# A change to a kernel

A Trainium2 kernel in raw Bass. Each change is traced through the code before it is run; then its result is given, and at the end why.

## The inputs

From the reference program:

~~~python
kernel_name = 'mk_seq_postln_d1_jaxref_r8_88af9b'
_drawn_inputs = setup_inputs
def setup_inputs(seed: int=0):
    np.random.seed(seed)
    _w = jnp.asarray
    def _L0_attn_setup():
        import jax, jax.numpy as jnp
        import numpy as np
        N_HEADS = 16
        MODEL_DIM = 128
        INPUT_DIM = 128
        HEAD_DIM = MODEL_DIM // N_HEADS
        key = jax.random.key(seed)
        k_x, k_wq, k_bq, k_wo, k_bo = jax.random.split(key, 5)
        B, S = (2, 256)
        x = jax.random.normal(k_x, (B, S, INPUT_DIM), dtype=jnp.float32)
        lim1 = 1.0 / np.sqrt(INPUT_DIM)
        w_qkv = jax.random.uniform(k_wq, (INPUT_DIM, 3 * MODEL_DIM), minval=-lim1, maxval=lim1, dtype=jnp.float32)
        b_qkv = jax.random.uniform(k_bq, (3 * MODEL_DIM,), minval=-lim1, maxval=lim1, dtype=jnp.float32)
        lim2 = 1.0 / np.sqrt(MODEL_DIM)
        w_out = jax.random.uniform(k_wo, (MODEL_DIM, MODEL_DIM), minval=-lim2, maxval=lim2, dtype=jnp.float32)
        b_out = jax.random.uniform(k_bo, (MODEL_DIM,), minval=-lim2, maxval=lim2, dtype=jnp.float32)
        return {'x': x, 'w_qkv': w_qkv, 'b_qkv': b_qkv, 'w_out': w_out, 'b_out': b_out}
    _L0_attn_in = _L0_attn_setup()
    def _L0_ffn_setup():
        import jax, jax.numpy as jnp
        import numpy as np
        D_MODEL, FF_DIM = (128, 256)
        N_SHARED, N_ROUTED, TOP_K = (1, 8, 2)
        BATCH, SEQ = (2, 256)
        key = jax.random.key(seed)
        ks = jax.random.split(key, 8)
        init = lambda k, shape: jax.random.normal(k, shape, jnp.float32) * 0.02
        x = jax.random.normal(ks[0], (BATCH, SEQ, D_MODEL), jnp.float32)
        Wg = init(ks[1], (D_MODEL, N_ROUTED))
        Ws1 = init(ks[2], (D_MODEL, FF_DIM))
        Ws3 = init(ks[3], (D_MODEL, FF_DIM))
        Ws2 = init(ks[4], (FF_DIM, D_MODEL))
        We1 = init(ks[5], (N_ROUTED, D_MODEL, FF_DIM))
        We3 = init(ks[6], (N_ROUTED, D_MODEL, FF_DIM))
        We2 = init(ks[7], (N_ROUTED, FF_DIM, D_MODEL))
        return {'x': x, 'Wg': Wg, 'Ws1': Ws1, 'Ws3': Ws3, 'Ws2': Ws2, 'We1': We1, 'We3': We3, 'We2': We2}
    _L0_ffn_in = _L0_ffn_setup()
    _d = {'L0_attn_x': _L0_attn_in['x'], 'L0_attn_w_qkv': _L0_attn_in['w_qkv'], 'L0_attn_b_qkv': _L0_attn_in['b_qkv'], 'L0_attn_w_out': _L0_attn_in['w_out'], 'L0_attn_b_out': _L0_attn_in['b_out'], 'L0_ffn_Wg': _L0_ffn_in['Wg'], 'L0_ffn_Ws1': _L0_ffn_in['Ws1'], 'L0_ffn_Ws3': _L0_ffn_in['Ws3'], 'L0_ffn_Ws2': _L0_ffn_in['Ws2'], 'L0_ffn_We1': _L0_ffn_in['We1'], 'L0_ffn_We3': _L0_ffn_in['We3'], 'L0_ffn_We2': _L0_ffn_in['We2']}
    _x0 = _d['L0_attn_x']
    _d['L0_attn_x'] = jax.random.normal(jax.random.fold_in(jax.random.key(seed), 1), (8, 512, 128), dtype=_x0.dtype)
    del _x0
    return _d
def setup_inputs(seed=0):
    import zlib
    import numpy as np
    out = dict(_drawn_inputs(seed))
    spreads = {}
    factors = {'L0_attn_w_qkv': 3.569,
     'L0_attn_b_qkv': 6.055,
     'L0_attn_w_out': 3.353,
     'L0_ffn_Wg': 8.0,
     'L0_ffn_Ws1': 8.0,
     'L0_ffn_Ws3': 8.0,
     'L0_ffn_Ws2': 8.0,
     'L0_ffn_We1': 8.0,
     'L0_ffn_We3': 8.0,
     'L0_ffn_We2': 8.0}
    for name, (base, spread) in spreads.items():
        noise = np.random.default_rng([zlib.crc32(name.encode()), seed]).standard_normal(out[name].shape)
        drawn = base * np.exp(spread * noise) if base else spread * noise
        out[name] = jnp.asarray(drawn.astype(out[name].dtype))
    for name, factor in factors.items():
        out[name] = (out[name] * factor).astype(out[name].dtype)
    return out
~~~

## The kernel

This version passes the check below. Parts that the changes do not touch are left out, as marked.

~~~python
from collections import namedtuple
from contextlib import ExitStack
import concourse.bass as bass
from concourse import mybir
F32 = mybir.dt.float32
F32R = mybir.dt.float32r
BF16 = mybir.dt.bfloat16
I32 = mybir.dt.int32
ALU = mybir.AluOpType
ACT = mybir.ActivationFunctionType
AX = mybir.AxisListType
P = 128
EPS = 1e-5
TOP_K = 2
class Jobs:
    def __init__(self, batches):
        self.quads = 4 * batches
        self.batches = batches
# ... lines 19 to 26 left out
        self.period = self.index["mT", 12] - self.index["mT", 8]
    def at(self, b, i, at):
        inner = not isinstance(b, int)
        s = 4 * b + i if not inner else 8
# ... lines 31 to 47 stand in the diff
        if at == 7 and i == 1 and (inner or 1 <= b <= self.batches):
            kinds.append("oT")
        return kinds
    def number(self, kind, b, i):
        if isinstance(b, int):
            return self.index[kind, 4 * b + i]
        return b * self.period + (self.index[kind, 8 + i] - 2 * self.period)
def layer(nc, x, w_qkv, b_qkv, w_out, b_out, wg, ws1, ws3, ws2, we1, we3, we2, out):
    B, S, D = x.shape
    E, _, F = we1.shape
    NC = 16
    HD = D // NC
    NCH = S // P
# ... lines 61 to 63 left out
    KR = 6 * HD
    KM = KR + 2
    HALF = P // 2
# ... lines 67 to 70 left out
    ROW = D + 2
# ... lines 72 to 74 left out
    jobs = Jobs(B)
# ... lines 76 to 79 left out
    with ctx:
        def sb(name, shape, dt=F32):
            return ctx.enter_context(nc.sbuf_tensor(name, shape, dt))
        def psum(name, shape):
            return ctx.enter_context(nc.psum_tensor(name, shape, F32))
        def sem(name):
            return ctx.enter_context(nc.semaphore(name))
# ... lines 87 to 105 left out
        ident = sb("ident", [P, P])
# ... lines 107 to 110 left out
        qkr = sb("qkr", [P, 2, 4, 32])
        parts = sb("parts", [P, 4, 6, 32], BF16)
# ... lines 113 to 119 stand in the diff
        pv_sb = sb("pv_sb", [P, 512])
        rden = sb("rden", [P, NCH, 4])
        vals = sb("vals", [P, NCH, 4, 4, HD])
        valsT = sb("valsT", [P, 512])
        xres = sb("xres", [P, NCH, D])
        res = sb("res", [P, NCH, D])
        stats = sb("stats", [P, NCH, 6])
# ... lines 127 to 132 stand in the diff
        rows = sb("rows", [P, NCH, TOP_K, ROW])
        ids_i = sb("ids_i", [P, NCH, TOP_K], I32)
# ... lines 135 to 137 left out
        tmp = sb("tmp", [P, NCH, E])
        hot = sb("hot", [P, TOP_K, NCH, E])
        both = sb("both", [P, NCH, E])
# ... lines 141 to 156 stand in the diff
        sel = sb("sel", [P, TOP_K, NCH, E])
        slot = sb("slot", [P, TOP_K, NCH])
        slot_i = sb("slot_i", [P, TOP_K, NCH], I32)
        all_ends = sb("all_ends", [P, B, E])
# ... lines 161 to 167 stand in the diff
        scoreB = psum("scoreB", [P, 2, 512])
        pvp = psum("pvp", [P, 512])
        shared = psum("shared", [P, 512])
# ... lines 171 to 176 left out
        cleared = sem("cleared")
        ones_set = sem("ones_set")
# ... lines 179 to 181 left out
        job_ready = sem("job_ready")
        job_read = sem("job_read")
# ... lines 184 to 186 left out
        stack_loaded = [sem("stack_loaded0"), sem("stack_loaded1")]
# ... lines 188 to 193 stand in the diff
        exp_done = sem("exp_done")
# ... lines 195 to 202 left out
        rstd_done = sem("rstd_done")
        x1_done = sem("x1_done")
        x1_stored = sem("x1_stored")
# ... lines 206 to 221 stand in the diff
            eng.wait_ge(s, value)
            if not isinstance(value, int) and eng.engine in ALONE:
                eng.sem_inc(passed, 1)
        def head_b(at):
            return at // 2 ^ 1
        def has(b, i, ahead):
            return not isinstance(b, int) or 0 <= 4 * b + i + ahead < QUADS
        def finishing(b):
            return not isinstance(b, int) or 1 <= b <= B
        def routing(b):
            return not isinstance(b, int) or 2 <= b <= B
# ... lines 233 to 240 left out
        def choose(dve, b, at):
            def done(n):
                dve.wait_ge(route_step, ROUTE_STEPS * b + n)
            def per_tile(ap):
                return ap[:, :, None].broadcast_to([P, NCH, E])
            experts = iota_e[:, None, :].broadcast_to([P, NCH, E])
            if at == 0:
# ... lines 248 to 255 stand in the diff
            elif at == 2:
                done(4)
                dve.scalar_tensor_tensor(tmp[:], tmp[:], float(E), experts, ALU.mult, ALU.add) \
                   .then_inc(route_step, 1)
                done(5)
                dve.tensor_reduce(pick[:], tmp[:], AX.X, ALU.min).then_inc(route_step, 1)
# ... lines 262 to 266 left out
            elif at == 4:
                done(8)
                dve.tensor_reduce(top[:, 1, :], g2[:], AX.X, ALU.max).then_inc(route_step, 1)
                done(9)
                dve.tensor_tensor(tmp[:], g2[:], per_tile(top[:, 1, :]), ALU.is_lt).then_inc(route_step, 1)
            elif at == 5:
                done(10)
                dve.scalar_tensor_tensor(tmp[:], tmp[:], float(E), experts, ALU.mult, ALU.add) \
# ... lines 275 to 373 stand in the diff
            for j in range(TOP_K):
                pool.tensor_copy(rows[:, :, j, 0:D], x1[:]).then_inc(rows_done, 1)
            need(pool, ids_done, b)
            pool.tensor_copy(rows[:, :, :, D].bitcast(I32), ids_i[:]).then_inc(rows_done, 1)
# ... lines 378 to 392 stand in the diff
            if kind == "xT":
                pe.wait_ge(x_loaded[i % 2], 16 * (2 * b + 2 + i // 2 + 1))
                ins = pe.transpose(shared[:, 0:P], xin[:, i % 2, :], ident[:])
            elif kind == "qkv":
# ... lines 397 to 399 left out
                if has(b, i, 4):
                    pe.matmul(shared[:, 0:P], wq[:], xT[:, i, :], start=True, stop=True)
                    ins = pe.matmul(shared[:, P:2 * P], wk[:], xT[:, i, :], start=True, stop=True)
                if has(b, i, 1):
                    for h in range(4):
                        for low in range(4):
                            ins = pe.matmul(shared[32 * low:32 * low + 32, 2 * P + 32 * h:2 * P + 32 * h + 32],
                                            xT[:, (i + 1) % 4, 32 * h:32 * h + 32],
# ... lines 408 to 415 stand in the diff
                    ins = pe.transpose(shared[:, c * P:(c + 1) * P], pv_sb[:, c * P:(c + 1) * P], ident[:])
            elif kind == "oT":
                for c in range(NCH):
                    ins = pe.transpose(shared[:, c * P:(c + 1) * P],
                                       vals[:, c].rearrange("p g h d -> p (g h d)"), ident[:])
            elif kind == "proj":
                pe.wait_ge(w_loaded, 16 * 7)
                for c in range(NCH):
                    ins = pe.matmul(shared[:, c * P:(c + 1) * P], valsT[:, c * P:(c + 1) * P], w_o[:],
                                    start=True, stop=True)
            elif kind == "x1T":
                pe.wait_ge(x1_done, b)
                for c in range(NCH):
                    ins = pe.transpose(shared[:, c * P:(c + 1) * P], x1[:, c, :], ident[:])
            elif kind == "counts":
                pe.wait_ge(route_step, ROUTE_STEPS * (b - 2) + CHOSEN)
                ins = count_rows(pe, shared)
            elif kind == "gate":
                for c in range(NCH):
                    ins = pe.matmul(shared[:, c * E:(c + 1) * E], x1T[:, c * P:(c + 1) * P], w_g[:],
                                    start=True, stop=True)
            ins.then_inc(job_ready, 1)
        def act_job(act, kind, b, i):
# ... lines 439 to 442 left out
            elif kind == "qkv":
                if has(b, i, 4):
# ... lines 445 to 447 left out
                    for k in range(2):
                        last = act.activation(qk32[:, k].rearrange("p h t -> p (h t)"), shared[:, k * P:(k + 1) * P],
                                              ACT.Identity, bias=bq[:, k:k + 1])
                if has(b, i, 1):
                    need(act, v_ready, q + 1)
# ... lines 453 to 458 stand in the diff
                act.activation(x1T[:], shared[:], ACT.Copy).then_inc(job_read, 1)
            elif kind == "gate":
                need(act, route_step, ROUTE_STEPS * (b - 2) + 1)
                act.activation(ge[:].rearrange("p t e -> p (t e)"), shared[:, 0:NCH * E], ACT.Exp,
                               scale=-1.0).then_inc(job_read, 1)
        def dve_job(dve, kind, b, i):
            q = 4 * b + i
            dve.wait_ge(job_ready, jobs.number(kind, b, i) + 1)
            if kind == "valsT":
                bank = shared[:].rearrange("p (q h c) -> p q h c", q=NCH, h=4)
                dve.wait_ge(job_read, jobs.number(kind, b, i))
                dve.reciprocal(rden[:], bank[:, :, :, HD]).then_inc(rden_done, 1)
                dve.wait_ge(rden_done, q - 1)
                if i == 2:
                    if not isinstance(b, int) or b >= 1:
                        dve.wait_ge(job_ready, jobs.number("oT", b, 1) + 1)
# ... lines 475 to 486 stand in the diff
                dve.tensor_tensor(res[:], shared[:].rearrange("p (q d) -> p q d", d=D), xres[:], ALU.add) \
                   .then_inc(job_read, 1)
# ... lines 489 to 518 stand in the diff
                sp.dma_start(x1_perm[b - 1, low], x1[32 * low:32 * low + 32]).then_inc(x1_stored, 16)
# ... lines 520 to 549 left out
        def attention_sync(sp):
# ... lines 551 to 580 left out
            def stage(b, i):
# ... lines 582 to 589 left out
                                 parts[:].rearrange("p h s t -> p (h s) t")).then_inc(parts_stored, 16)
# ... lines 591 to 597 stand in the diff
                    if has(b, i, -1):
                        need(sp, b_ready, 16 * q)
                    st = (i + 3) % 4
                    if isinstance(b, int) and n < 4:
                        sp.wait_ge(ones_set, n + 1)
# ... lines 603 to 625 left out
        def attention_gpsimd(pool):
# ... lines 627 to 636 left out
            def columns_of_blanks():
                pool.wait_ge(cleared, CLEARS)
                pool.memset(v[:, :, :, :, HD:HD + 1], 1.0).then_inc(blank_done, 1)
                pool.memset(blank[:, D:D + 1].bitcast(I32), 2 * TOP_K * TILES * P).then_inc(blank_done, 1)
            def clear_slots(n):
                pool.wait_ge(blank_done, 2)
                pool.dma_start(slots_dram[n * 8 * P:(n + 1) * 8 * P, :].rearrange("(p r) d -> p r d", p=P),
                               blank[:, None, :].broadcast_to([P, 8, ROW])).then_inc(scattered, 16)
# ... lines 645 to 655 stand in the diff
                    need(pool, parts_stored, 16 * n)
                    need(pool, split_done, n)
                    high, mid, low = parts[:, :, 0::5], parts[:, :, 1:5:3], parts[:, :, 2:4]
# ... lines 659 to 661 left out
                    pool.tensor_tensor(rest, full, high, ALU.subtract).then_inc(split_step, 1)
# ... lines 663 to 665 left out
                    pool.tensor_tensor(low, rest, mid, ALU.subtract).then_inc(split_done, 1)
                if isinstance(b, int) and q == -4:
                    columns_of_blanks()
                if has(b, i, 1):
                    need(pool, job_read, jobs.number("qkv", b, i) + 1)
                    need(pool, pv_done, q)
                    pool.wait_ge(w_loaded, 16 * 7)
                    pool.tensor_tensor(v[:, (i + 1) % 2, :, :, 0:HD], v_raw[:],
# ... lines 674 to 679 stand in the diff
                    need(pool, xr_loaded, 64 * b)
                    pool.tensor_tensor(xres[:], xres[:], b_o[:, None, :].broadcast_to([P, NCH, D]), ALU.add) \
                        .then_inc(xres_done, 1)
                if isinstance(b, int) and -1 <= q < SLOTS // 8 - 1:
# ... lines 684 to 686 left out
                if isinstance(b, int) and b == 1 and i == 3:
                    pool.wait_ge(scattered, CLEARED)
# ... lines 689 to 705 stand in the diff
            act.activation(wk[:].rearrange("p (d c) -> p c d", d=HD), w_raw[:, :, 1, :], ACT.Copy).then_inc(wk_done, 1)
            def stage(b, i):
                q = 4 * b + i
                if has(b, i, -2):
                    act.wait_ge(pv_done, q - 1)
                    if has(b, i, -3):
                        bb, ii = (b, i - 1) if i else (b - 1, 3)
                        act.wait_ge(job_ready, jobs.number("valsT", bb, ii) + 1)
                    act.activation(pv_sb[:], pvp[:], ACT.Copy).then_inc(pv_copied, 1)
                for j in range(4):
                    for u in range(2):
                        for c in range(2):
                            if has(b, i, 0):
                                act.wait_ge(b_ready, 16 * q + 4 * j + 2 * u + c + 1)
                                if j == 0 and u == 0 and c == 0:
                                    need(act, pv_done, q - 1)
# ... lines 722 to 728 stand in the diff
            act.wait_ge(pv_done, QUADS)
            act.wait_ge(job_ready, jobs.number("valsT", B, 0) + 1)
            act.activation(pv_sb[:], pvp[:], ACT.Copy).then_inc(pv_copied, 1)
        def attention_vector(dve):
# ... lines 733 to 738 left out
            def stage(b, i):
                q = 4 * b + i
# ... lines 741 to 781 stand in the diff
            pe.wait_ge(setup, 2)
            def stage(b, i):
# ... lines 784 to 786 left out
                def score_a(at, c):
                    if has(b, i, 2):
# ... lines 789 to 792 left out
                        ins = pe.matmul(scoreA[:, at % 2, c], qs[row:row + KR, st, j // 2, qc * P:(qc + 1) * P],
# ... lines 794 to 858 left out
        fmr = lb([4])
# ... lines 860 to 868 stand in the diff
        y2_rows = y2_dram[1:1 + TOP_K * TILES * P, :].rearrange("(b p c j) d -> b p (c j d)", p=P, c=NCH, j=TOP_K)
# ... lines 870 to 873 left out
        counts_read = sem("counts_read")
# ... lines 875 to 925 left out
        def moe_gpsimd(pool):
            pool.wait_ge(pv_done, QUADS)
            pool.iota(block_no_i[:], pattern=[[0, 1]], base=0, channel_multiplier=1).then_inc(late_const, 1)
            pool.memset(turn[:], 1.0).then_inc(late_const, 1)
# ... lines 930 to 938 stand in the diff
                need(pool, norm_done, 4 * n)
                pool.tensor_tensor(frs[:], fve[:], half[:], ALU.pow).then_inc(frs_done, 1)
                need(pool, frs_done, n + 1)
                pool.tensor_tensor(fmr[:], fneg[:], frs[:], ALU.mult).then_inc(fmr_done, 1)
# ... lines 943 to 956 left out
        def moe_sync(sp):
# ... lines 958 to 966 left out
            def block(g, r):
# ... lines 968 to 971 left out
                if exists(k, r):
                    at = NBUF * g.odd + r
                    sp.dma_start(eb[:, at, :], slots_dram[bass.ds(n * P, P), :]).then_inc(block_loaded[at], 16)
# ... lines 975 to 978 left out
                sp.wait_ge(out_stored[slot], 16 * (B // 2))
# ... lines 980 to 1013 stand in the diff
                                             ALU.mult).then_inc(owner_done, 1)
                    dve.wait_ge(owner_done, 1)
                    dve.tensor_reduce(owner[:], passed_ends[:].rearrange("p b e -> p (b e)"), AX.X, ALU.add) \
# ... lines 1017 to 1282 left out
~~~

## The check

Each version is built for the chip and then run in the instruction-level simulator with its race detector on. The run must end, and the outputs must be finite and agree with the reference within bounds. A version can fail by a data race, a semaphore race, a deadlock, NaN or inf, wrong values, a read of memory that it has not written, or a refusal by the build. The simulator fills memory that was never written with NaN and refuses most reads of bytes that still belong to an earlier tile. The race detector takes semaphore waits and drains, with what follows from them, as order. Queue order serves between TensorE's matmuls and transposes, except in the row-tile case below; on another engine it does not order a compute instruction's write after an earlier compute instruction's read, whatever the distance. It also counts as data races, when nothing orders them, two engines on one PSUM bank and 32-partition quadrant, reads included; two matmuls from different row tiles of one tiling mode into one bank and quadrant; and two Pool instructions in which different Q7 cores both read or both write the same 16 partitions, the cores being counted from each operand's start partition. A wait on an engine's compute instruction covers its earlier compute instructions. Most reads of SBUF or PSUM bytes last written under another tensor's name are refused, padding included.

## Change 1, to the kernel above

~~~diff
--- before.py
+++ after.py
@@ -31,17 +31,17 @@
         kinds = []
         if at == 0 and i == 2 and (inner or 1 <= b <= self.batches):
             kinds.append("proj")
-        if at == 5 and i == 3 and (inner or 1 <= b <= self.batches):
+        if at == 1 and i == 3 and (inner or 1 <= b <= self.batches):
             kinds.append("x1T")
-        if at == 1 and (inner or 0 <= s + 1 < self.quads):
+        if at == 2 and (inner or 0 <= s + 1 < self.quads):
             kinds.append("mT")
-        if at == 2 and i == 1 and (inner or 2 <= b <= self.batches):
+        if at == 7 and i == 0 and (inner or 2 <= b <= self.batches):
             kinds.append("counts")
         if at == 3 and (inner or 0 <= s - 2 < self.quads):
             kinds.append("valsT")
         if at == 4 and (inner or s + 4 < self.quads):
             kinds.append("xT")
-        if at == 7 and i == 3 and (inner or 1 <= b <= self.batches):
+        if at == 5 and i == 3 and (inner or 1 <= b <= self.batches):
             kinds.append("gate")
         if at == 6 and (inner or s + 4 < self.quads or 0 <= s + 1 < self.quads):
             kinds.append("qkv")
@@ -113,7 +113,9 @@
         qs = sb("qs", [P, 4, 2, 512], BF16)
         ks = sb("ks", [P, 4, 2, 512], BF16)
         mx = sb("mx", [P, 2, 4, NCH])
-        m2 = sb("m2", [16, 2, P], BF16)
+        mh = sb("mh", [P, 16], BF16)
+        ms = sb("ms", [P, 2, 16])
+        m2 = sb("m2", [32, P], BF16)
         v_raw = sb("v_raw", [P, 4, NCH, HD])
         v = sb("v", [P, 2, 4, NCH, 32])
         prob = sb("prob", [P, 2, 4, NCH, 512])
@@ -127,6 +129,7 @@
         mv = sb("mv", [P, NCH, 2])
         veps = sb("veps", [P, NCH])
         half = sb("half", [P, NCH])
+        minus = sb("minus", [P, NCH])
         rstd = sb("rstd", [P, NCH])
         x1 = sb("x1", [P, NCH, D])
         x1T = valsT
@@ -141,16 +144,14 @@
         top = sb("top", [P, TOP_K, NCH])
         pick = sb("pick", [P, NCH])
         tot = sb("tot", [P, NCH])
-        before = sb("before", [P, NCH, E])
-        count = sb("count", [P, E, NCH])
-        cum = sb("cum", [P, E, NCH])
+        places = sb("places", [P, (NCH + 1) * E])
         fits = sb("fits", [P, E, NCH])
-        held = sb("held", [P, E])
-        held2 = sb("held2", [P, E])
-        room = sb("room", [P, E])
+        held = sb("held", [P, NCH + 1, E])
+        base = sb("base", [P, E])
         shift = sb("shift", [P, E])
-        shift2 = sb("shift2", [P, E])
+        opened = sb("opened", [P, E])
         more = sb("more", [P, E])
+        first = sb("first", [P, E])
         ends = sb("ends", [P, E])
         end = sb("end", [P, 1])
         pos = sb("pos", [P, NCH, E])
@@ -161,7 +162,6 @@
         iota_i = sb("iota_i", [P, E], I32)
         iota_e = sb("iota_e", [P, E])
         limits = sb("limits", [P, NCH])
-        after_tile0 = sb("after_tile0", [P, E, NCH])
         ones = sb("ones", [P, P])
         lower = sb("lower", [P, P])
         scoreA = psum("scoreA", [P, 2, 2, 512])
@@ -188,6 +188,7 @@
         a_ready = sem("a_ready")
         max_done = sem("max_done")
         msplit_step = sem("msplit_step")
+        msplit_done = sem("msplit_done")
         m_loaded = sem("m_loaded")
         v_ready = sem("v_ready")
         b_ready = sem("b_ready")
@@ -206,16 +207,20 @@
         rows_done = sem("rows_done")
         const_done = sem("const_done")
         route_step = sem("route_step")
+        weigh_step = sem("weigh_step")
         ids_done = sem("ids_done")
         scattered = sem("scattered")
         CLEARED = 16 * (SLOTS // 8)
-        CONSTS = 11
+        CONSTS = 9
         high_done = sem("high_done")
         low_done = sem("low_done")
         SPLITS = [(QUADS - 2, at) for at in (1, 3, 5, 7)] + [(QUADS - 1, at) for at in (1, 3, 5, 6, 7)]
-        ROUTE_STEPS = 44
+        TOPS = 9
         CHOSEN = 14
-        PLACED = 38
+        ROUTE_STEPS = 31
+        CHOOSE_AT = {(3, 6): 0, (3, 7): 1, (0, 0): 2, (0, 1): 3, (0, 2): 4, (0, 4): 5, (0, 5): 6}
+        PLACE_AT = {(1, 0): 0, (1, 1): 1, (1, 2): 2, (1, 4): 3, (1, 5): 4, (1, 6): 5, (1, 7): 6, (2, 5): 7, (2, 6): 8,
+                    (2, 7): 9}
         def need(eng, s, value):
             if isinstance(value, int) and value <= 0:
                 return
@@ -248,8 +253,9 @@
                 dve.tensor_scalar(tmp[:], ge[:], 1.0, None, ALU.add).then_inc(route_step, 1)
                 done(1)
                 dve.reciprocal(g[:], tmp[:]).then_inc(route_step, 1)
+            elif at == 1:
                 done(2)
-            elif at == 1:
+                need(dve, weigh_step, 4 * b)
                 dve.tensor_reduce(top[:, 0, :], g[:], AX.X, ALU.max).then_inc(route_step, 1)
                 done(3)
                 dve.tensor_tensor(tmp[:], g[:], per_tile(top[:, 0, :]), ALU.is_lt).then_inc(route_step, 1)
@@ -275,99 +281,92 @@
                    .then_inc(route_step, 1)
                 done(11)
                 dve.tensor_reduce(pick[:], tmp[:], AX.X, ALU.min).then_inc(route_step, 1)
-            elif at == 6:
+            else:
                 done(12)
                 dve.tensor_tensor(hot[:, 1], experts, per_tile(pick[:]), ALU.is_equal).then_inc(route_step, 1)
                 done(13)
                 dve.tensor_tensor(both[:], hot[:, 0], hot[:, 1], ALU.add).then_inc(route_step, 1)
-            else:
-                dve.tensor_tensor(tot[:], top[:, 0, :], top[:, 1, :], ALU.add).then_inc(route_step, 1)
-                done(15)
-                dve.reciprocal(tot[:], tot[:]).then_inc(route_step, 1)
-                done(16)
-                need(dve, scattered, CLEARED + 16 * NCH * TOP_K * b)
-                dve.scalar_tensor_tensor(rows[:, :, :, D + 1].rearrange("p t j -> p j t"), top[:],
-                                         1.0 / (1 + TOP_K), tot[:, None, :].broadcast_to([P, TOP_K, NCH]),
-                                         ALU.mult, ALU.mult).then_inc(route_step, 1)
-        def read_counts(dve, b, bank, read):
-            dve.wait_ge(route_step, ROUTE_STEPS * b + 17)
-            dve.tensor_copy(before[:], bank[:, 0:NCH * E].rearrange("p (t e) -> p t e", e=E)) \
-               .then_inc(route_step, 1)
-            dve.wait_ge(route_step, ROUTE_STEPS * b + 18)
-            dve.tensor_copy(count[:], bank[:, NCH * E:2 * NCH * E].rearrange("p (t e) -> p e t", e=E)) \
-               .then_inc(read, 1)
+        def read_counts(dve, bank, read):
+            dve.tensor_copy(places[:], bank[:, 0:(NCH + 1) * E]).then_inc(read, 1)
         def read_counts_job(dve, b):
-            n = jobs.number("counts", b, 1)
+            n = jobs.number("counts", b, 0)
             dve.wait_ge(job_ready, n + 1)
-            read_counts(dve, b - 2, shared, job_read)
+            read_counts(dve, shared, job_read)
             dve.wait_ge(job_read, n + 1)
         def place(dve, b, at):
             def done(n):
                 dve.wait_ge(route_step, ROUTE_STEPS * b + n)
-            def per_expert(ap):
-                return ap[:, :, None].broadcast_to([P, E, NCH])
-            def by_tile(ap):
-                return ap[:, None, :].broadcast_to([P, NCH, E])
+            def by_tile(ap, tiles=NCH):
+                return ap[:, None, :].broadcast_to([P, tiles, E])
+            beyond = places[:, 0:NCH * E].rearrange("p (t e) -> p t e", e=E)
+            after = places[:, NCH * E:(NCH + 1) * E]
             if at == 0:
-                dve.tensor_tensor_scan(cum[:].rearrange("p e t -> p (e t)"),
-                                       after_tile0[:].rearrange("p e t -> p (e t)"),
-                                       count[:].rearrange("p e t -> p (e t)"), 0.0, ALU.mult, ALU.add) \
+                dve.tensor_tensor(pos[:], beyond, by_tile(base[:]), ALU.add).then_inc(route_step, 1)
+                dve.tensor_tensor(fits[:], after[:, :, None].broadcast_to([P, E, NCH]),
+                                  limits[:, None, :].broadcast_to([P, E, NCH]), ALU.is_gt).then_inc(route_step, 1)
+            elif at == 1:
+                done(16)
+                dve.tensor_reduce(more[:], fits[:], AX.X, ALU.add).then_inc(route_step, 1)
+            elif at == 2:
+                done(17)
+                dve.tensor_tensor_scan(ends[:], ones[:, 0:E], more[:], end[:, 0:1], ALU.mult, ALU.add) \
                    .then_inc(route_step, 1)
-                dve.tensor_tensor(fits[:], per_expert(room[:]), limits[:, None, :].broadcast_to([P, E, NCH]),
-                                  ALU.add).then_inc(route_step, 1)
-                done(19)
-                dve.tensor_tensor(held2[:], held[:], cum[:, :, NCH - 1], ALU.add).then_inc(route_step, 1)
-                done(21)
-                dve.tensor_tensor(fits[:], per_expert(held2[:]), fits[:], ALU.is_gt).then_inc(route_step, 1)
+                dve.scalar_tensor_tensor(held[:], by_tile(more[:], NCH + 1), -float(P), by_tile(after, NCH + 1),
+                                         ALU.mult, ALU.add).then_inc(route_step, 1)
+            elif at == 3:
+                done(18)
+                dve.tensor_tensor(first[:], ends[:], more[:], ALU.subtract).then_inc(route_step, 1)
+                dve.tensor_copy(end[:], ends[:, E - 1:E]).then_inc(route_step, 1)
+            elif at == 4:
+                done(20)
+                dve.scalar_tensor_tensor(shift[:], first[:], float(P), base[:], ALU.mult, ALU.subtract) \
+                   .then_inc(route_step, 1)
+                dve.tensor_copy(all_ends[:, bass.ds(b, 1), :], ends[:, None, :]).then_inc(route_step, 1)
+            elif at == 5:
                 done(22)
-                dve.tensor_reduce(more[:], fits[:], AX.X, ALU.add).then_inc(route_step, 1)
-                dve.tensor_tensor(cum[:], cum[:], count[:], ALU.subtract).then_inc(route_step, 1)
-            elif at == 1:
-                done(23)
-                dve.tensor_tensor_scan(ends[:], ones[:, 0:E], more[:], 0.0, ALU.mult, ALU.add) \
+                dve.scalar_tensor_tensor(tmp[:], beyond, 0.0, by_tile(shift[:]), ALU.is_ge, ALU.mult) \
                    .then_inc(route_step, 1)
+                dve.scalar_tensor_tensor(opened[:], more[:], 0.0, shift[:], ALU.is_gt, ALU.mult) \
+                   .then_inc(route_step, 1)
+            elif at == 6:
                 done(24)
-                dve.tensor_tensor(cum[:], cum[:], per_expert(held[:]), ALU.add).then_inc(route_step, 1)
-                done(25)
-                dve.tensor_scalar(ends[:], ends[:], end[:, 0:1], None, ALU.add).then_inc(route_step, 1)
+                dve.tensor_tensor(pos[:], pos[:], tmp[:], ALU.add).then_inc(route_step, 1)
+                dve.scalar_tensor_tensor(base[:], more[:], float(P), base[:], ALU.mult, ALU.add) \
+                   .then_inc(route_step, 1)
+            elif at == 7:
                 done(26)
-                dve.tensor_tensor(pos[:], before[:], cum[:].rearrange("p e t -> p t e"), ALU.add) \
-                   .then_inc(route_step, 1)
-            elif at == 2:
-                done(27)
-                dve.tensor_tensor(shift2[:], ends[:], more[:], ALU.subtract).then_inc(route_step, 1)
-                done(28)
-                dve.tensor_tensor(tmp[:], pos[:], by_tile(room[:]), ALU.is_ge).then_inc(route_step, 1)
-                done(29)
-                dve.scalar_tensor_tensor(shift2[:], shift2[:], float(P), room[:], ALU.mult, ALU.subtract) \
-                   .then_inc(route_step, 1)
-                done(30)
-                dve.tensor_tensor(pos[:], pos[:], by_tile(shift[:]), ALU.add).then_inc(route_step, 1)
-                done(31)
-                dve.tensor_tensor(shift2[:], shift2[:], shift[:], ALU.subtract).then_inc(route_step, 1)
-            elif at == 3:
-                done(33)
-                dve.tensor_tensor(tmp[:], tmp[:], by_tile(shift2[:]), ALU.mult).then_inc(route_step, 1)
-                done(34)
-                dve.tensor_tensor(pos[:], pos[:], tmp[:], ALU.add).then_inc(route_step, 1)
-                done(35)
                 dve.tensor_tensor(sel[:], hot[:], pos[:, None].broadcast_to([P, TOP_K, NCH, E]), ALU.mult) \
                    .then_inc(route_step, 1)
-                done(36)
+                done(27)
+                dve.tensor_tensor(base[:], base[:], opened[:], ALU.add).then_inc(route_step, 1)
+            elif at == 8:
+                done(28)
                 dve.tensor_reduce(slot[:], sel[:], AX.X, ALU.add).then_inc(route_step, 1)
-                done(37)
+            else:
+                done(30)
                 dve.tensor_copy(slot_i[:], slot[:]).then_inc(route_step, 1)
-            else:
-                dve.scalar_tensor_tensor(shift2[:], more[:], 0.0, shift2[:], ALU.is_gt, ALU.mult) \
-                   .then_inc(route_step, 1)
-                done(39)
-                dve.tensor_tensor(shift[:], shift[:], shift2[:], ALU.add).then_inc(route_step, 1)
-                dve.scalar_tensor_tensor(room[:], more[:], float(P), room[:], ALU.mult, ALU.add) \
-                   .then_inc(route_step, 1)
-                dve.tensor_copy(held[:], held2[:]).then_inc(route_step, 1)
-                dve.tensor_copy(end[:], ends[:, E - 1:E]).then_inc(route_step, 1)
-                dve.tensor_copy(all_ends[:, bass.ds(b, 1), :], ends[:, None, :]).then_inc(route_step, 1)
                 done(ROUTE_STEPS)
+        def split_maxima(pool, b, i):
+            n = 4 * b + i + 2
+            need(pool, max_done, 8 * (n + 1))
+            if has(b, i, 1):
+                need(pool, job_ready, jobs.number("mT", b, i) + 1)
+            maxima = mx[:, i % 2].rearrange("p h q -> p (h q)")
+            pool.tensor_copy(mh[:], maxima).then_inc(msplit_step, 1)
+            need(pool, msplit_step, n + 1)
+            pool.tensor_copy(ms[:, 0], mh[:]).then_inc(msplit_done, 1)
+            pool.tensor_tensor(ms[:, 1], maxima, mh[:], ALU.subtract).then_inc(msplit_done, 1)
+        def weigh_rows(pool, b):
+            need(pool, route_step, ROUTE_STEPS * b + TOPS)
+            pool.tensor_tensor(tot[:], top[:, 0, :], top[:, 1, :], ALU.add).then_inc(weigh_step, 1)
+            need(pool, weigh_step, 4 * b + 1)
+            pool.tensor_scalar(tot[:], tot[:], float(1 + TOP_K), None, ALU.mult).then_inc(weigh_step, 1)
+            need(pool, weigh_step, 4 * b + 2)
+            pool.tensor_tensor(tot[:], tot[:], minus[:], ALU.pow).then_inc(weigh_step, 1)
+            need(pool, weigh_step, 4 * b + 3)
+            pool.tensor_tensor(rows[:, :, :, D + 1].rearrange("p t j -> p j t"), top[:],
+                               tot[:, None, :].broadcast_to([P, TOP_K, NCH]), ALU.mult).then_inc(weigh_step, 1)
+            need(pool, weigh_step, 4 * b + 4)
         def copy_rows(pool, b):
             need(pool, x1_done, b + 1)
             need(pool, scattered, CLEARED + 16 * NCH * TOP_K * b)
@@ -378,15 +377,19 @@
             need(pool, rows_done, 3 * (b + 1))
             pool.tensor_scalar(ids_i[:], ids_i[:], NCH * P * TOP_K, None, ALU.add).then_inc(ids_done, 1)
         def scatter_rows(pool, b, copies):
-            need(pool, route_step, ROUTE_STEPS * b + PLACED)
+            need(pool, route_step, ROUTE_STEPS * (b + 1))
             for n in copies:
                 t, j = divmod(n, TOP_K)
                 pool.indirect_dma_start(slots_dram, bass.IndirectOffsetOnAxis(ap=slot_i[:, j, t:t + 1], axis=0),
                                         rows[:, t, j, :], None).then_inc(scattered, 16)
         def count_rows(pe, bank):
             both_flat = both[:].rearrange("p t e -> p (t e)")
-            pe.matmul(bank[:, 0:NCH * E], lower[:], both_flat, start=True, stop=True)
-            return pe.matmul(bank[:, NCH * E:2 * NCH * E], ones[:], both_flat, start=True, stop=True)
+            pe.matmul(bank[:, 0:(NCH + 1) * E], ident[:], held[:].rearrange("p t e -> p (t e)"), start=True, stop=False)
+            pe.matmul(bank[:, 0:NCH * E], lower[:], both_flat, start=False, stop=False)
+            for t in range(NCH, 0, -1):
+                ins = pe.matmul(bank[:, (NCH + 1 - t) * E:(NCH + 1) * E], ones[:], both_flat[:, 0:t * E],
+                                start=False, stop=(t == 1))
+            return ins
         def pe_job(pe, kind, b, i):
             q = 4 * b + i
             need(pe, job_read, jobs.number(kind, b, i))
@@ -408,8 +411,8 @@
                                             wv[:].rearrange("p (q l) d -> p l q d", l=4)[:, low],
                                             start=True, stop=True)
             elif kind == "mT":
-                pe.wait_ge(max_done, 8 * (q + 2))
-                ins = pe.transpose(shared[0:16, 0:P], mx[:, (i + 1) % 2].rearrange("p h q -> p (h q)"), ident[:])
+                pe.wait_ge(msplit_done, 2 * (q + 2))
+                ins = pe.transpose(shared[0:32, 0:P], ms[:].rearrange("p m x -> p (m x)"), ident[:])
             elif kind == "valsT":
                 pe.wait_ge(pv_copied, q - 1)
                 for c in range(NCH):
@@ -453,6 +456,9 @@
                     last = act.activation(v_raw[:].rearrange("p h c d -> p (h c d)"), shared[:, 2 * P:3 * P],
                                           ACT.Copy)
                 last.then_inc(job_read, 1)
+            elif kind == "mT":
+                need(act, m_loaded, 32 * (q + 1))
+                act.activation(m2[:], shared[0:32, 0:P], ACT.Copy).then_inc(job_read, 1)
             elif kind == "oT":
                 act.activation(valsT[:], shared[:], ACT.Copy).then_inc(job_read, 1)
             elif kind == "x1T":
@@ -475,12 +481,6 @@
                 dve.tensor_tensor(vals[:, :, (i - 2) % 4], bank[:, :, :, 0:HD],
                                   rden[:, :, :, None].broadcast_to([P, NCH, 4, HD]), ALU.mult) \
                     .then_inc(job_read, 1)
-            elif kind == "mT":
-                need(dve, m_loaded, 32 * (q + 1))
-                dve.tensor_scalar(m2[:, 0, :], shared[0:16, 0:P], -1.0, None, ALU.mult).then_inc(msplit_step, 1)
-                need(dve, msplit_step, q + 2)
-                dve.scalar_tensor_tensor(m2[:, 1, :], shared[0:16, 0:P], -1.0, m2[:, 0, :], ALU.mult,
-                                         ALU.subtract).then_inc(job_read, 1)
             elif kind == "proj":
                 dve.wait_ge(xres_done, b)
                 need(dve, x1_done, b - 1)
@@ -489,30 +489,26 @@
         def statistics(dve, b, at):
             if at == 1:
                 dve.wait_ge(job_read, jobs.number("proj", b, 2) + 1)
-            if at in (1, 3):
-                for c in range(at - 1, at + 1):
+            if at in (1, 2):
+                for c in range(2 * at - 2, 2 * at):
                     dve.bn_stats(stats[:, c, :], res[:, c, :]).then_inc(stats_done, 1)
-            if at == 5:
+            if at == 4:
                 dve.wait_ge(stats_done, NCH * b)
                 dve.sem_inc(passed, 1)
                 for c in range(NCH):
                     dve.bn_aggr(mv[:, c, :], stats[:, c, :]).then_inc(mv_done, 1)
-        def normalize(dve, b, at):
-            if at == 1:
-                dve.wait_ge(rstd_done, b)
-                need(dve, x1_stored, 64 * (b - 1))
-                need(dve, rows_done, 3 * (b - 1))
-            if at in (1, 3):
-                for c in range(at - 1, at + 1):
-                    ins = dve.tensor_scalar(x1[:, c, :], res[:, c, :], mv[:, c, 0:1], rstd[:, c:c + 1],
-                                            ALU.subtract, ALU.mult)
-                if at == 3:
-                    ins.then_inc(x1_done, 1)
-        def deviation(pool, b):
+        def normalize(pool, b):
             need(pool, mv_done, NCH * b)
             pool.tensor_scalar(veps[:], mv[:, :, 1], EPS, None, ALU.add).then_inc(veps_done, 1)
             need(pool, veps_done, b)
             pool.tensor_tensor(rstd[:], veps[:], half[:], ALU.pow).then_inc(rstd_done, 1)
+            need(pool, rstd_done, b)
+            need(pool, x1_stored, 64 * (b - 1))
+            need(pool, rows_done, 3 * (b - 1))
+            for c in range(NCH):
+                ins = pool.tensor_scalar(x1[:, c, :], res[:, c, :], mv[:, c, 0:1], rstd[:, c:c + 1],
+                                         ALU.subtract, ALU.mult)
+            ins.then_inc(x1_done, 1)
         def store_x1(sp, b):
             need(sp, x1_done, b)
             for low in range(4):
@@ -591,7 +587,7 @@
                 if has(b, i, 1):
                     sp.wait_ge(job_read, jobs.number("mT", b, i) + 1)
                     for m in range(2):
-                        sp.dma_start(qs[KR + m::HALF, (i + 1) % 4].rearrange("p h x -> p (h x)"), m2[:, m, :]) \
+                        sp.dma_start(qs[KR + m::HALF, (i + 1) % 4].rearrange("p h x -> p (h x)"), m2[16 * m:16 * m + 16]) \
                           .then_inc(m_loaded, 16)
                 if has(b, i, 3):
                     need(sp, parts_stored, 16 * (n + 1))
@@ -645,11 +641,13 @@
             def stage(b, i):
                 q = 4 * b + i
                 if finishing(b) and i == 2:
-                    deviation(pool, b)
+                    normalize(pool, b)
                 if scattering(b) and i == 3:
                     if has(b, i, 3):
                         need(pool, stack_loaded[(i + 3) % 2], 16 * STACK_DMAS * (2 * b + (i + 3) // 2 + 1))
                     scatter_rows(pool, b - 2, SCATTERED_AT[i, 0])
+                if has(b, i, 2):
+                    split_maxima(pool, b, i)
                 if has(b, i, 4):
                     n = q + 4
                     need(pool, job_read, jobs.number("qkv", b, i) + 1)
@@ -674,6 +672,7 @@
                                        bv[:, None].broadcast_to([P, 4, NCH, HD]), ALU.add).then_inc(v_ready, 1)
                 if routing(b) and i == 0:
                     copy_rows(pool, b - 2)
+                    weigh_rows(pool, b - 2)
                 if scattering(b) and i >= 2:
                     scatter_rows(pool, b - 2, SCATTERED_AT[i, 1])
                 if finishing(b) and i == 0:
@@ -689,17 +688,15 @@
             def routing_constants():
                 pool.iota(iota_i[:], pattern=[[1, E]], base=0, channel_multiplier=0).then_inc(const_done, 1)
                 pool.memset(ones[:], 1.0).then_inc(const_done, 1)
-                pool.memset(after_tile0[:], 1.0).then_inc(const_done, 1)
                 for low in range(4):
-                    pool.wait_ge(const_done, 3 + low)
+                    pool.wait_ge(const_done, 2 + low)
                     pool.iota(ids_i[32 * low:32 * low + 32], pattern=[[TOP_K * 4, NCH], [1, TOP_K]],
                               base=1 + TOP_K * low, channel_multiplier=TOP_K * NC).then_inc(const_done, 1)
-                pool.wait_ge(const_done, 7)
+                pool.wait_ge(const_done, 6)
                 pool.affine_select(out=lower[:], in_=ones[:], compare_op=ALU.is_gt, fill=0.0, base=0,
                                    pattern=[[1, P]], channel_multiplier=-1).then_inc(const_done, 1)
                 pool.tensor_copy(iota_e[:], iota_i[:]).then_inc(const_done, 1)
                 pool.tensor_scalar(limits[:], iota_i[:, 0:NCH], float(P), None, ALU.mult).then_inc(const_done, 1)
-                pool.memset(after_tile0[:, :, 0:1], 0.0).then_inc(const_done, 1)
             run_stages(pool, stage)
         def attention_scalar(act):
             act.wait_ge(qkv_loaded, 16)
@@ -722,7 +719,7 @@
                                 act.activation(prob[:, i % 2, head_b(2 * j), 2 * u + c, :], scoreB[:, c], ACT.Exp,
                                                scale=SCALE).then_inc(exp_done, 1)
                         for kind in jobs.at(b, i, 2 * j + u):
-                            if kind not in ("valsT", "proj", "mT", "counts"):
+                            if kind not in ("valsT", "proj", "counts"):
                                 act_job(act, kind, b, i)
             run_stages(act, stage)
             x_high(act, 0)
@@ -741,41 +738,41 @@
                 for at in range(8):
                     if has(b, i, 2):
                         dve.wait_ge(a_ready, 8 * (q + 2) + at + 1)
+                        if at == 0:
+                            need(dve, msplit_done, 2 * (q + 1))
                         h = at // 2
                         dve.tensor_reduce(mx[:, i % 2, h % 2 * 2 + h // 2, at % 2 * 2:at % 2 * 2 + 2], scoreA[:, at % 2], AX.X,
                                           ALU.max).then_inc(max_done, 1)
                     for kind in jobs.at(b, i, at):
-                        if kind in ("valsT", "proj", "mT"):
+                        if kind in ("valsT", "proj"):
                             dve_job(dve, kind, b, i)
                     if isinstance(b, int) and q == QUADS and at == 7:
                         x_low(dve, 0)
-                    if i == 0 and at % 2 and routing(b):
-                        if at == 1:
-                            dve.wait_ge(job_read, jobs.number("gate", b - 1, 3) + 1)
-                            dve.wait_ge(const_done, CONSTS)
-                        choose(dve, b - 2, at - 1)
-                        choose(dve, b - 2, at)
-                    if i == 1 and at == 2 and routing(b):
-                        read_counts_job(dve, b)
-                    if i == 1 and at >= 3 and at % 2 and routing(b):
-                        place(dve, b - 2, at // 2 - 1)
                     if i == 2 and finishing(b):
                         statistics(dve, b, at)
-                    if i == 2 and at >= 5 and at % 2 and routing(b):
-                        place(dve, b - 2, at // 2 + 1)
-                    if i == 3 and finishing(b):
-                        normalize(dve, b, at)
+                    if (i, at) in PLACE_AT and routing(b) and not (isinstance(b, int) and b == B):
+                        place(dve, b - 2, PLACE_AT[i, at])
+                    if i == 3 and at == 6 and finishing(b):
+                        dve.wait_ge(job_read, jobs.number("gate", b, 3) + 1)
+                        dve.wait_ge(const_done, CONSTS)
+                    if i == 3 and (i, at) in CHOOSE_AT and finishing(b):
+                        choose(dve, b - 1, CHOOSE_AT[i, at])
+                    if i == 0 and (i, at) in CHOOSE_AT and routing(b):
+                        choose(dve, b - 2, CHOOSE_AT[i, at])
+                    if i == 0 and at == 7 and routing(b):
+                        read_counts_job(dve, b)
                     if isinstance(b, int) and (q, at) in SPLITS:
                         split_weights(SPLITS.index((q, at)))
             dve.memset(v[:], 0.0).then_inc(cleared, 1)
-            dve.memset(ks[:, 0], 1.0).then_inc(ones_set, 1)
-            dve.memset(ks[:, 1], 1.0).then_inc(ones_set, 1)
+            dve.memset(ks[:, 0], -1.0).then_inc(ones_set, 1)
+            dve.memset(ks[:, 1], -1.0).then_inc(ones_set, 1)
             dve.memset(half[:], -0.5).then_inc(cleared, 1)
-            for state in (held, room, shift, end):
+            dve.memset(minus[:], -1.0).then_inc(cleared, 1)
+            for state in (held, base, end):
                 dve.memset(state[:], 0.0).then_inc(cleared, 1)
             dve.memset(blank[:], 0.0).then_inc(cleared, 1)
-            dve.memset(ks[:, 2], 1.0).then_inc(ones_set, 1)
-            dve.memset(ks[:, 3], 1.0).then_inc(ones_set, 1)
+            dve.memset(ks[:, 2], -1.0).then_inc(ones_set, 1)
+            dve.memset(ks[:, 3], -1.0).then_inc(ones_set, 1)
             dve.wait_ge(cleared, CLEARS)
             run_stages(dve, stage)
         def attention_tensor(pe):
@@ -860,9 +857,9 @@
         owner = lb([1])
         owner_i = lb([P], I32)
         late_owner = shared[0:1, 0:P]
-        BESIDE = {0: ("counts", "valsT"), 1: ("oT",), 2: ("proj",), 7: ("x1T",), 8: ("gate",)}
+        BESIDE = {0: ("valsT",), 1: ("oT",), 2: ("proj",), 7: ("x1T",), 8: ("gate",)}
         COUNT_AT, OWNER_AT = 16, 24
-        STAGE_OF = {"counts": 1, "valsT": 1, "oT": 1, "proj": 2, "x1T": 3, "gate": 3}
+        STAGE_OF = {"valsT": 1, "oT": 1, "proj": 2, "x1T": 3, "gate": 3}
         early = prob[:, 0].rearrange("p h c t -> p (h c t)")
         yb = early[:, TILES * D:TILES * D + 2 * 4 * TOP_K * D].rearrange("p (b c j d) -> p b c j d", b=2, c=4, j=TOP_K)
         z = early[:, TILES * D + 2 * 4 * TOP_K * D:][:, 0:2 * 4 * D].rearrange("p (b c d) -> p b c d", b=2, c=4)
@@ -930,9 +927,10 @@
             pool.wait_ge(late_const, 2)
             pool.tensor_copy(block_no[:], block_no_i[:]).then_inc(late_const, 1)
             pool.memset(turn[:, :, E - 1:E], float(1 - E)).then_inc(late_const, 1)
-            deviation(pool, B)
+            normalize(pool, B)
             scatter_rows(pool, B - 2, range(NCH * TOP_K))
             copy_rows(pool, B - 1)
+            weigh_rows(pool, B - 1)
             scatter_rows(pool, B - 1, range(NCH * TOP_K))
             def final_deviation(n):
                 need(pool, fve_done, 2 * (n + 1))
@@ -980,34 +978,32 @@
         def moe_vector(dve):
             def beside(n):
                 if n == 0:
-                    read_counts_job(dve, B)
                     dve_job(dve, "valsT", B, 1)
+                    place(dve, B - 2, 0)
                 elif n in (1, 2):
-                    place(dve, B - 2, n - 1)
+                    for at in range(5 * n - 4, 5 * n + 1 if n == 1 else 10):
+                        place(dve, B - 2, at)
                 elif n == 3:
                     dve_job(dve, "proj", B, 2)
                     statistics(dve, B, 1)
                 elif n == 4:
-                    statistics(dve, B, 3)
-                    statistics(dve, B, 5)
-                elif n == 5:
-                    place(dve, B - 2, 2)
-                elif n == 6:
-                    normalize(dve, B, 1)
-                    normalize(dve, B, 3)
-                elif n in (7, 8):
-                    place(dve, B - 2, n - 4)
+                    statistics(dve, B, 2)
+                    statistics(dve, B, 4)
                 elif n == 9:
                     dve.wait_ge(job_read, jobs.number("gate", B, 3) + 1)
                     choose(dve, B - 1, 0)
-                elif n in range(10, 17):
+                elif n in range(10, 16):
                     choose(dve, B - 1, n - 9)
                 elif n == 17:
                     dve.wait_ge(counts_ready, 1)
-                    read_counts(dve, B - 1, shared, counts_read)
+                    read_counts(dve, shared, counts_read)
                     dve.wait_ge(counts_read, 1)
-                elif n in range(18, 23):
-                    place(dve, B - 1, n - 18)
+                elif n in range(18, 22):
+                    for at in range(2 * n - 36, 2 * n - 34):
+                        place(dve, B - 1, at)
+                elif n == 22:
+                    place(dve, B - 1, 8)
+                    place(dve, B - 1, 9)
                 elif n == OWNER_AT - 1:
                     dve.wait_ge(late_const, 4)
                     dve.scalar_tensor_tensor(passed_ends[:], all_ends[:], block_no[:, 0:1], turn[:], ALU.is_le,
~~~

### Trace

1. Diff in order.
 - `Jobs.at`: x1T to (3,1), mT to 2, counts to (0,7), gate to (3,5).
 - Buffers: `mh`, `ms`, `m2` [32,P], `minus`, `places`, `held` [P,5,E], `base`, `opened`, `first`; `room`, `cum`, `after_tile0` and others go.
 - Semaphores and constants: `msplit_done`, `weigh_step`; `CONSTS` 9, `ROUTE_STEPS` 31, `TOPS` 9, new stage tables.
 - `choose` loses its last branch, with `need(dve, scattered, ...)`; `read_counts` and `place` are rewritten.
 - New Pool routines `split_maxima`, `weigh_rows`, and `normalize` moved to Pool; `scatter_rows` waits for `ROUTE_STEPS * (b + 1)`.
 - `count_rows` accumulates in PSUM; mT transposes `ms`; ACT evacuates `m2`.
 - Sync reads `m2[16*m:16*m+16]`; `ks` is set to -1; setup memsets change.
 - `BESIDE`, `STAGE_OF`, `moe_gpsimd` and `beside` are rescheduled.

2. Constant counts. `cleared`: v, half, minus, held, base, end, blank give 7; before they were v, half, held, room, shift, end, blank, also 7, so the unprinted `CLEARS` still fits. `const_done`: iota 1, ones 2, four ids 6, lower 7, iota_e 8, limits 9. `CONSTS = 9` agrees.

3. Route steps. The choose parts end at 14, and `top[:, 1]` is step 9, which is `TOPS`. Place: pos 15, fits 16, more 17, ends 18, held 19, first 20, end 21, shift 22, all_ends 23, tmp 24, opened 25, pos 26, base 27, sel 28, base 29, slot 30, slot_i 31. Each `done` covers its operands: `done(27)` covers base 27 and opened 25; `done(28)` covers sel. The next batch begins after `done(ROUTE_STEPS)`. The chain is ordered on DVE.

4. Are the placement values right? `count_rows` starts with identity times `held` over 5E columns, adds `lower` over 4E, then for t=4 `ones` into E..5E, down to t=1 into 4E..5E. Chunk c receives the totals of tiles below c, and chunk 4 the full total. The Trainium skill's PSUM page says only the first matmul should clear the written bits, which `start=True` on the first alone does, and it covers all 5E columns. With base 0 and held 0, beyond >= 0 gets shift = first*128 - base, so slot = beyond + first*128. Afterwards held drops by 128*more and base becomes (first+more)*128, which yields the same slots for continuing rows; with more=0 nothing shifts. Values hold.

5. Maxima. At stage q, `split_maxima` has n=q+2 and waits `max_done` 8*(q+3). mT at stage q waits 2*(q+2), meaning the split of stage q-1. The write of `ms` waits for mT(q), the reader of split q+1. DVE at stage q rewrites the `mx` half used by split q and waits `msplit_done` 2*(q+1). For q=-2, n=0 and nothing is needed. Signs: `ks` rows -1 times +maximum replace 1 times -maximum. ACT writes `m2` after `m_loaded` 32*(q+1). Ordered, and no cycle appears in the printed waits.

6. Normalize on Pool. `x1` is overwritten after `x1_stored`, `rows_done` 3*(b-1) and mv_done; mv follows proj's job, which PE issued after the previous x1T. `res` and `mv` are rewritten after proj's wait for `x1_done` b-1. Each operand is SBUF, legal for Pool.

7. weigh_rows. `rows[..., D + 1]` is written after `copy_rows` waited `scattered` on the same engine. `top` is overwritten only after `need(dve, weigh_step, 4 * b)`. tot = (3*(g1+g2))^-1, matching the removed factor 1/(1+TOP_K). This piece is sound.

8. The removed `need(dve, scattered, CLEARED + 16 * NCH * TOP_K * b)` was also DVE's only printed direct wait for the scatters of earlier batches. DVE still writes `slot_i` at step 31, and each `indirect_dma_start` reads `slot_i[:, j, t:t + 1]`. Does something else order that write after the previous batch's scatters?

9. Middle trip, stage b. `copy_rows(b-2)` at (b,0) waits for the scatters through batch b-3. The split at (b,1) follows it on Pool; PE's mT at (b,2,2) waits for that split; DVE's valsT at (b,2,3) waits for a later `job_ready`. The slot_i write falls at (2,7). The new chain closes the middle trips.

10. The tail, batch B-2. Its `place` parts 6 to 9 run in `beside(2)`. At (B,0) Pool waits for the scatters of B-3, but `split_maxima` no longer runs there, since 4B+2 exceeds the quads. Pool's later signals are weigh_step and `xres_done`; DVE meets `xres_done` in `proj` at n=3, after slot_i, and weigh_step at n=10. Choose part 1 of batch B-2 ran at (B-1,3,7) and waited only for weigh of B-3, whose `copy_rows` covers scatters through B-4. No printed wait reaches DVE by n=2.

11. The tail, batch B-1. Pool runs `normalize(pool, B)`, `scatter_rows(pool, B - 2, ...)`, `copy_rows(pool, B - 1)`, `weigh_rows(pool, B - 1)`. DVE writes `slot_i` for B-1 in `beside(22)`. Its waits before that include `xres_done` B and weigh_step 4*(B-1), both from (B,0); proj's `x1_done` B-1, signalled earlier still; gate's job, which descends from `x1_done` B, signalled before the scatters; and `counts_ready`, whose printed inputs `both` and `held` are DVE's own. None follows B-2's scatters. `late_const` 4 at n=23 precedes them as well. Formerly choose part 7 waited for `CLEARED + 128*(B-1)` before this place.

12. Could issue order help? The scatters are on Pool's queue and the overwrite is on DVE. The Trainium skill's DMA page says the completion semaphore is the ordering available, and no printed DVE line waits for it here. The shared-expert lines of `moe_vector` are left out; nothing printed suggests a `scattered` wait there.

13. Remaining places. The counts job for B now falls at (B,0,7), and the DVE loop reads it there; `BESIDE` drops it consistently. The scatter wait for 31*(b+1) equals slot_i's step. The `end` initial operand of the scan is an SBUF [P,1] scalar.

14. Weighing: arithmetic, counts and the steady state close. What remains is DVE's overwrite of `slot_i` in the tail, twice, against indirect DMAs that read it as offsets, with the former wait deleted. The forecast is a data race, tempered by the unprinted DVE lines.

Verdict before the run: it fails with a data race (chance of passing: 27 in 100).

### Result

The version failed with a data race.

~~~text
RaceCondition: Single-core race (core 0)
WRITE(slot_i) without proper synchronization with prior op READ(slot_i) that updates scattered to 800, but this WRITE only waited on scattered >= 784.
Prior Instruction I-1586 :  PL DMACopy out=[dt.float32@slots_dram_set:[[130, 9216], [1, 130]]] in=[dt.float32@rows_set:[[1040, 128], [1, 130]], dt.int32@slot_i_set:[[8, 128], [1, 1]], R[Pool_last_index_1584]] queue=qPoolDynamic mode=Copy oob_is_err=True cce_op=AluOpType.bypass single_packet=False ant_dge_precooked=False  update:S[scattered]+=16
Current Instruction I-4656 : DVE TensorCopy wait:S[route_step]>=216 out=[dt.int32@slot_i_set:[[8, 128], [1, 8]]] in=[dt.float32@slot_set:[[8, 128], [1, 8]]]  update:S[route_step]++1
~~~

## Trying a fix

Step 10 found it. The DVE write's `route_step` 216 is 31*6+30, so batch B-2 = 6. With CLEARED 144, 784 ends batch 4; Pool's read raising `scattered` to 800 is batch 5's first scatter. A wait at the `slot_i` write also mends step 11's B-1.

~~~diff
--- before.py
+++ after.py
@@ -345,4 +345,5 @@
             else:
                 done(30)
+                need(dve, scattered, CLEARED + 16 * NCH * TOP_K * b)
                 dve.tensor_copy(slot_i[:], slot[:]).then_inc(route_step, 1)
                 done(ROUTE_STEPS)
~~~

The wait covers every scatter through batch b-1 before `slot_i` changes: 912 for batch 6, 1040 for batch 7. Batch b's own scatters follow `route_step` 31*(b+1), which follows this wait, so no uncounted increment races and no cycle closes. Pool issues batch 6's scatters before batch 7's place without needing it. No space or step count changes. The risk left is a second fault in the rescheduled tail or in left-out lines. Chance of passing: 85 in 100.

The patched version passed the check.

The run confirms that ordering DVE's `slot_i` write after the earlier batches' scatters closes the reported race; the patched version was not run on a chip. The patch cures the fault: the wait the change deleted returns, moved to the write that needs it. It gives up any overlap of that write with those scatters in the tail. It covers batch B-1 too, though no run tested that overwrite alone. The passing run reported nothing else to mend.

## Why change 1 failed

An engine's overwrite of an indirect DMA's offsets must be ordered after the DMA's read of them. The Trainium skill's DMA page names the completion semaphore as the ordering that a kernel author has, and here that wait may be the engine's own or reach it through another engine's wait. Before the change, `choose` waited on `scattered` ahead of each placement. A chip could be harmed: nothing ordered the write after the DMA's read, and offsets overwritten too early would send rows to wrong slots. Whether a chip's timing exposes it was not tried.

The trace in hindsight. The forecast was right. Step 10 decided it and step 8 had named the deleted wait. Step 10's list of Pool's later signals is short: `copy_rows` at (B,0) also raises `rows_done` and `ids_done`, but no printed DVE line waits for either, so its conclusion stands.

Step 4 is false in "held drops by 128*more". `held` becomes `after` minus 128·more, so with 100 rows and one block it goes from 0 to -28, not -128; the slots it derives still hold.

Step 11's second overwrite, batch B-1 in `beside(22)`, is what the printed lines show, but no run shown reached it without the wait; the patched version has the wait there too, since it stands in `place`. Steps 11 and 12 lean on left-out `moe_vector` lines. The failing run settles that nothing there ordered the B-2 write; for B-1 it settles nothing.

To carry over. When a computation moves to another engine and its semaphore wait leaves the old one, check whether that wait also protected a buffer the old engine still uses, and follow the substitute order through the last batches, where loop guards switch signals off.
